# A change to a kernel

A Trainium2 kernel in raw Bass. Each change is traced through the code before it is run; then its result is given, and at the end why.

## The inputs

From the reference program:

~~~python
kernel_name = 'mk_gnn_preln_d4_gnn_r64_4281f3'
~~~

The reference program's inputs, by name, type and shape:

~~~text
x: float32 [100000, 64]
src: int32 [50000]
dst: int32 [50000]
edge_attr_16: float32 [50000, 16]
edge_type_4: int32 [50000]
edge_weight1: float32 [50000, 1]
node_type_2: int32 [100000]
L0_gnn_w1_l: float32 [64, 128]
L0_gnn_w1_r: float32 [64, 128]
L0_gnn_w1_e: float32 [1, 128]
L0_gnn_att1: float32 [8, 16]
L0_gnn_b1: float32 [128]
L0_gnn_w2_l: float32 [128, 128]
L0_gnn_w2_r: float32 [128, 128]
L0_gnn_w2_e: float32 [1, 128]
L0_gnn_att2: float32 [2, 64]
L0_gnn_b2: float32 [64]
L0_gnn_wc: float32 [64, 64]
L0_gnn_bc: float32 [64]
L0_gnn_ln_g: float32 [64]
L0_gnn_ln_b: float32 [64]
L0_gnn_wr: float32 [64, 64]
L0_gnn_br: float32 [64]
L0_gnn_lnr_g: float32 [64]
L0_gnn_lnr_b: float32 [64]
L1_gnn_W: float32 [64, 64]
L1_gnn_a: float32 [1, 128]
L2_gnn_weight: float32 [8, 64, 64]
L2_gnn_w_comp: float32 [16, 8]
L2_gnn_bias: float32 [1, 64]
L3_gnn_W_l: float32 [64, 64]
L3_gnn_b_l: float32 [64]
L3_gnn_W_r: float32 [64, 64]
L3_gnn_b_r: float32 [64]
L3_gnn_W_e: float32 [16, 64]
L3_gnn_att: float32 [4, 16]
L3_gnn_bias: float32 [64]
L3_gnn_gamma: float32 [64]
L3_gnn_beta: float32 [64]
~~~

## The kernel

This version passes the check below. Parts that the changes do not touch are left out, as marked.

~~~python
from contextlib import ExitStack
import concourse.bass as bass
from concourse import mybir
ALU = mybir.AluOpType
ACT = mybir.ActivationFunctionType
F32 = mybir.dt.float32
I32 = mybir.dt.int32
BF16 = mybir.dt.bfloat16
X = mybir.AxisListType.X
P = 128
N, D = 100000, 64
E = 50000
CH = 512
J = CH // P
NCH = -(-E // CH)
EP = NCH * CH
EF = EP // P
# ... lines 18 to 45 left out
def steps(eng, body, last=NIT):
# ... lines 47 to 49 left out
def hold(eng, turn, *waits):
    for sem, value in waits:
        eng.wait_ge(sem, value)
        eng.sem_inc(turn, 1)
def rows(dram, n):
    return dram[bass.ds(n * CH, CH), :].rearrange("(p j) d -> p j d", j=J)
def words(dram, n):
    return dram[bass.ds(n * CH, CH)].rearrange("(p j) -> p j", j=J)
def rows_by(dram, n, per):
    return dram[bass.ds(n * P * per, P * per), :].rearrange("(p j) d -> p j d", j=per)
def words_by(dram, n, per):
    return dram[bass.ds(n * P * per, P * per)].rearrange("(p j) -> p j", j=per)
def rows_of_two(dram, n):
    return dram[bass.ds(n * 2 * CH, 2 * CH), :].rearrange("(u p j) d -> p u j d", u=2, j=J)
def words_of_two(dram, n):
    return dram[bass.ds(n * 2 * CH, 2 * CH)].rearrange("(u p j) -> p u j", u=2, j=J)
def line_of_two(dram, n, parts):
    return dram[bass.ds(n * 2 * CH, 2 * CH)].unsqueeze(0).partition_broadcast(parts)
def by_chunk(dram):
    return dram.rearrange("(n p j) -> p n j", p=P, j=J)
def cols(dram, n):
    return dram[:, bass.ds(n * CH, CH)]
def line(dram, n, parts):
    return dram[bass.ds(n * CH, CH)].unsqueeze(0).partition_broadcast(parts)
def flow(eng, stages, total=NCH, slots=2, looped=True, alike=None):
    stages = [(s[0], s[1], total if len(s) < 3 else s[2]) for s in stages]
    lag = max(s for s, _, _ in stages)
    first = -(-(lag + slots) // slots) * slots
    last = (alike or total) // slots * slots
    if not looped:
        first = last = total
    def step(t):
        for s, fn, chunks in stages:
            n = t - s
            if 0 <= n < chunks:
                fn(n, n % slots, n // slots, n >= slots)
    for t in range(first):
        step(t)
    if looped:
        with eng.Fori(first // slots, last // slots) as i:
            for u in range(slots):
                for s, fn, _ in stages:
                    n = i * slots + (u - s)
                    fn(n, (u - s) % slots, i + (u - s) // slots, True)
    for t in range(last, total + lag):
        step(t)
def later(n, least=1):
    return not isinstance(n, int) or n >= least
def chunks_of(k, slots, total=NCH):
# ... lines 99 to 104 stand in the diff
        self.semaphores = []
        ctx.callback(self.close)
    def close(self):
        if self.semaphores:
            self.nc.clear_and_free_semaphores(self.semaphores)
            self.nc.all_engine_barrier()
    def sb(self, name, shape, dt=F32):
        return self.ctx.enter_context(self.nc.sbuf_tensor(f"{self.tag}_{name}", shape, dt))
    def ps(self, name, shape, dt=F32):
        return self.ctx.enter_context(self.nc.psum_tensor(f"{self.tag}_{name}", shape, dt))
    def sem(self, name):
        self.semaphores.append(self.nc.alloc_semaphore(f"{self.tag}_{name}"))
        return self.semaphores[-1]
    def sems(self, name, n=U):
        return [self.sem(f"{name}{i}") for i in range(n)]
def prologue_block(nc, a, T, C):
    with ExitStack() as ctx:
        m = Mem(nc, ctx, "su")
        dstp = m.sb("dstp", [P, EF], I32)
        dstc = m.sb("dstc", [P, EF], I32)
        dstn = m.sb("dstn", [P, EF], I32)
        ewp = m.sb("ewp", [P, EF])
        etp = m.sb("etp", [P, EF], I32)
        fp = m.sb("fp", [P, EF])
        fc = m.sb("fc", [P, EF])
        fn = m.sb("fn", [P, EF])
        st = m.sb("st", [P, EF])
        keep = m.sb("keep", [P, EF])
        en = m.sb("en", [P, EF])
        t1 = m.sb("t1", [P, EF])
        scat = m.sb("scat", [P, EF], I32)
        scatx = m.sb("scatx", [P, EF], I32)
        t2 = m.sb("t2", [P, EF])
        etf = m.sb("etf", [P, EF])
        pos = m.sb("pos", [P, EF], I32)
        eap = m.sb("eap", [18, EP - E])
        ones = m.sb("ones", [2, CH * 7])
        minus = m.sb("minus", [1, 1])
        beyond = m.sb("beyond", [1, EP - E], I32)
        ewb = [m.sb(f"ewb{i}", [P, EF], BF16) for i in range(3)]
        rest = [m.sb(f"rest{i}", [P, EF]) for i in range(2)]
        pads, loads, stores = m.sem("pads"), m.sem("loads"), m.sem("stores")
        cst, dv, pl = m.sem("cst"), m.sem("dv"), m.sem("pl")
        wl, xlc = m.sem("wl"), m.sem("xlc")
        ab = m.sb("ab", [D, 2, P])
        pi = m.sb("pi", [P, 1], I32)
        p5 = m.sb("p5", [P, 1], I32)
        counted = m.sb("counted", [P, EF], I32)
        s_ab, s_iota, s_p5, s_pe, s_end = (m.sem(x) for x in "ab iota p5 pe end".split())
        pw = m.ps("pw", [P, P])
        pt = m.ps("pt", [D, D])
        pf = m.ps("pf", [P, 2, P])
# ... lines 157 to 171 left out
        bk, bp = m.ps("bk", [P, SF]), m.ps("bp", [P, SF])
# ... lines 173 to 180 left out
        def current_at_turns():
            cur, out = 0, []
            for k in merges:
                if k > inner:
                    out.append(cur)
                    cur = (cur + k - inner) % 2
                    out.append(cur)
# ... lines 188 to 190 left out
        def _(dve):
# ... lines 192 to 202 left out
            for t, v in ((C["ident"], 0.0), (C["att1b"], 0.0),
# ... lines 204 to 244 left out
            def halves(t, d):
                by = t[:, :].rearrange("p (g two d) -> p g two d", two=2, d=d)
# ... lines 247 to 252 left out
            def exchange(cur, d):
                h_ = lambda t: t[:, :].rearrange("p (g d) -> p g d", d=d)
                (ka, kb), (pa, pb) = halves(key[cur], d), halves(pay[cur], d)
                nk, np_ = halves(key[1 - cur], d), halves(pay[1 - cur], d)
                v.tensor_tensor(h_(tmp[0]), ka, kb, ALU.is_gt)
                ch(v.tensor_tensor(h_(tmp[1]), pb, pa, ALU.subtract))
# ... lines 259 to 261 left out
                v.tensor_tensor(np_[0], pa, h_(tmp[2]), ALU.add)
# ... lines 263 to 302 left out
            for name, heads, again in (("att1", 8, 1), ("att2", 2, 1), ("att3", 4, 2)):
                att = C[name + "b"]
                rows_ = att.shape[0]
# ... lines 306 to 313 left out
            v.tensor_copy(C["count"][:, :], counted[:, :])
# ... lines 315 to 323 left out
        def _(pool):
            nc.gpsimd.iota(pos[:, :], [[1, EF]], base=0, channel_multiplier=EF).then_inc(pl, 1)
            pool.wait_ge(pads, 1)
            nc.gpsimd.affine_select(out=C["ident"][:, :], in_=C["ident"][:, :], compare_op=ALU.not_equal, fill=1.0,
# ... lines 328 to 460 left out
        def _(pe):
            pe.wait_ge(s_id, 1)
            for n, cur in enumerate(current_at_turns()):
                pe.wait_ge(s_tq, n + 1)
                for tile_, bank in ((key[cur], bk), (pay[cur], bp))[:2 if n // 2 + 1 == len(turns) else 1]:
                    for b in range(SF // P):
                        last = nc.tensor.transpose(bank[:, b * P:(b + 1) * P], tile_[:, b * P:(b + 1) * P], C["ident"][:, :])
# ... lines 468 to 471 left out
            nc.tensor.transpose(pt[:, :], C["w1"][:, :], C["ident"][0:D, 0:D])
            for q in range(2):
                last = nc.tensor.transpose(pf[:, q, :], C["wflat"][:, q, :, :].rearrange("p c i -> p (c i)"), C["ident"][:, :])
# ... lines 475 to 512 left out
def row_moments(nc, x, bn):
    for g in range(x.shape[1]):
        last = nc.vector.bn_stats(bn[:, g, :], x[:, g, :])
# ... lines 516 to 523 left out
    ch(v.tensor_tensor(b3, b1, b1, ALU.mult))
    ch(v.scalar_tensor_tensor(b1, b3, 16.0, b2, ALU.mult, ALU.add))
    ch(v.tensor_scalar(b3.bitcast(I32), b1.bitcast(I32), -0.5, ROOT_SEED, ALU.mult, ALU.add))
    ch(v.tensor_tensor(b2, b3, b3, ALU.mult))
    ch(v.scalar_tensor_tensor(b1, b2, ROOT_SCALE, b1, ALU.mult, ALU.mult))
    v.scalar_tensor_tensor(b2, b1, ROOT_A[0], b1, ALU.add, ALU.mult)
    ch(v.scalar_tensor_tensor(y, b1, ROOT_B[0], b1, ALU.add, ALU.mult))
    ch(v.scalar_tensor_tensor(b3, b2, ROOT_A[1], b3, ALU.add, ALU.mult))
    ch(v.scalar_tensor_tensor(y, y, ROOT_B[1], b3, ALU.add, ALU.mult))
    v.scalar_tensor_tensor(bias, mean2, -0.5, y, ALU.mult, ALU.mult).then_inc(ready, 1)
def gat_block(nc, a, T, C, tag, H, R, wide):
    with ExitStack() as ctx:
        m = Mem(nc, ctx, tag)
        W = P if wide else D
        SL = 4
        L = 2 if wide else 3
        slots = range(SL)
        NE = 18 if tag == "g" else 9
        xg = [m.sb(f"xg{k}", [P, J, 2, XW if tag == "a" else W]) for k in slots]
        start = [m.sb(f"start{k}", [P, CH]) for k in slots]
        ext = [m.sb(f"ext{k}", [NE, CH], F32 if tag == "g" else BF16) for k in slots]
        hT = [m.sb(f"hT{k}", [P, CH]) for k in slots]
        hT2 = [m.sb(f"hT2{k}", [P, CH]) for k in slots] if wide else None
        zt = [m.sb(f"zt{k}", [R, CH]) for k in slots]
        xl = [m.sb(f"xl{k}", [R, CH]) for k in slots]
        r = [m.sb(f"r{k}", [P, CH + 1]) for k in slots]
        ed = [m.sb(f"ed{k}", [P, 2, CH]) for k in slots]
        ex = [m.sb(f"ex{k}", [P, 2, CH]) for k in slots]
        rp = m.sb("rp", [P, CH])
        both = R < P
        if not both:
            den = [m.sb(f"den{k}", [P, CH]) for k in slots]
        recT = [m.sb(f"recT{k}", [P, J, H]) for k in slots]
        msg = m.sb("msg", [R, CH])
        num = [m.sb(f"num{k}", [P, CH]) for k in slots]
        if wide:
            heads = [m.sb(f"heads{k}", [P, J, H, D]) for k in slots]
        oE = [m.sb(f"oE{k}", [P, J, 2, R] if tag == "g" else [P, J, D if wide else R]) for k in slots]
        if not wide:
            bn = m.sb("bn", [P, J * 2, 6])
            sm = m.sb("sm", [P, 6, J * 2])
            hn = [m.sb(f"hn{k}", [P, J, 2, D]) for k in slots]
        if tag == "a":
            kind = [m.sb(f"kind{k}", [P, 2, J], I32) for k in slots]
            s_gst = m.sems("gst", SL)
        if tag == "g":
            em = [m.sb(f"em{k}", [P, J]) for k in slots]
            s_em = m.sems("em", SL)
# ... lines 572 to 577 stand in the diff
        S = {n: m.sem(n) for n in names.split()}
        block = ctx.enter_context(nc.Block())
        split = lambda t: t.rearrange("r (p j) -> r p j", j=J)
        table = T[{"a": "XL", "b": "H1", "g": "D3"}[tag]]
        NG = 16 * J * 2
        NXST = 16 if tag == "a" else 32
        stored_rows = not wide
        @block.sync
        def _(sp):
            def stored(n, k, q, old):
                if old:
                    hold(sp, S["spturn"], (S["hn"], n - SL + 1))
                sp.dma_start(xb[k][:, :, :, :], rows(T["XSD"], n).rearrange("p j (s d) -> p j s d", s=2)
                             ).then_inc(s_xb[k], 16)
            def extras(n, k, q, old):
                if old:
                    hold(sp, S["spturn"], (S["z"], n - SL + 1))
                src = cols(T["EA" if tag == "g" else "EWP"], n)
                sp.dma_start(ext[k][:, :], src).then_inc(s_ext[k], 16)
            def starts(n, k, q, old):
                if old:
                    hold(sp, S["spturn"], (S["ed"], n - SL + 1))
                sp.dma_start(start[k][:, :], line(T["START"], n, P)).then_inc(s_start[k], 16)
            def masks(n, k, q, old):
                if old:
                    hold(sp, S["spturn"], (S["bs"], n - SL + 1))
                sp.dma_start(em[k][:, :], words(T["ENDM"], n)).then_inc(s_em[k], 16)
            def keep_rows(n, k, q, old):
                hold(sp, S["spturn"], (s_g[k], NG * (q + 1)))
                sp.dma_start(rows(T["XSD"], n).rearrange("p j (s d) -> p j s d", s=2), xg[k][:, :, :, 0:D]
                             ).then_inc(s_xst[k], 16)
            def keep_kinds(n, k, q, old):
                hold(sp, S["spturn"], (S["at"], n + 1))
                for i, name in enumerate(("KSRC", "KDST")):
                    sp.dma_start(words(T[name], n), kind[k][:, i, :]).then_inc(s_gst[k], 16)
            if tag == "a":
                flow(sp, [(1, extras), (1, starts), (2, keep_rows), (3, keep_kinds)], slots=SL)
                for k in slots:
                    sp.wait_ge(s_gst[k], 32 * chunks_of(k, SL))
            elif tag == "b":
                sp.dma_start(by_chunk(T["PSRC"]), C["at"][:, 0, :].rearrange("p (n j) -> p n j", j=J)).then_inc(s_ps, 16)
                flow(sp, [(1, extras), (1, starts)], slots=SL)
                sp.wait_ge(s_ps, 16)
            else:
                flow(sp, [(0, stored), (1, extras), (1, starts), (2, masks)], slots=SL)
        @block.gpsimd
        def _(pool):
            def gather(n, k, q, old):
                if old and wide:
                    hold(pool, S["turn"], (S["hT"], n - SL + 1))
                elif old:
                    hold(pool, S["turn"], (S["hn"], n - SL + 1), (s_xst[k], NXST * q))
                    if tag == "a":
                        hold(pool, S["turn"], (S["at"], n - SL + 1))
# ... lines 632 to 637 left out
            flow(pool, [(0, gather)], slots=SL, looped=False)
        @block.vector
        def _(dve):
# ... lines 641 to 662 left out
            def leaky(n, k, q, old):
                if wide:
# ... lines 665 to 709 left out
            def quotients(n, k, q, old):
# ... lines 711 to 718 left out
                if wide:
# ... lines 720 to 737 left out
            if wide:
                stages = [(L, leaky), (L + 2, quotients), (L + 1, denominator), (L + 1, sums), (L, maximum)]
            else:
                stages = [(L, leaky), (L + 2, quotients), (L + 1, sums), (L, maximum), (L - 2, norm)]
                if not both:
                    stages.insert(2, (L + 1, denominator))
            flow(dve, stages, slots=SL)
# ... lines 745 to 749 left out
        def _(act):
# ... lines 751 to 771 left out
            def turned(n, k, q, old):
# ... lines 773 to 775 left out
                if wide:
                    f(hT2[k][:, :], bT2[:, :], ACT.Copy)
                f(hT[k][:, :], bT[:, :], ACT.Copy).then_inc(S["h"], 1)
            def features(n, k, q, old):
# ... lines 780 to 782 left out
                if wide:
# ... lines 784 to 799 left out
            def results(n, k, q, old):
# ... lines 801 to 806 left out
            if wide:
                stages = [(L - 1, features), (L - 2, turned), (L, exponents), (L + 2, results)]
            else:
                stages = [(L, values), (L, features), (L - 1, normed), (L - 1, turned), (L, exponents), (L + 2, results)]
            flow(act, stages, slots=SL, looped=tag != "a")
# ... lines 812 to 826 left out
        def _(pe):
# ... lines 828 to 831 left out
            def turn(n, k, q, old):
                if wide:
                    pe.wait_ge(s_g[k], NG * (q + 1))
                else:
                    pe.wait_ge(S["hn"], n + 1)
                if later(n):
                    pe.wait_ge(S["h"], n)
                if wide:
                    for j in range(J):
                        tr(split(bT2[:, :])[:, :, j], xg[k][:, j, 1, :], C["ident"][:, :])
                for j in range(J):
                    src = xg[k][:, j, 0, :] if wide else hn[k][:, j, :, :].rearrange("p s d -> p (s d)")
                    last = tr(split(bT[:, :])[:, :, j], src, C["ident"][:, :])
                last.then_inc(S["hT"], 1)
            def project(n, k, q, old):
                pe.wait_ge(s_ext[k], 16 * (q + 1))
                pe.wait_ge(S["h"], n + 1)
                if later(n):
                    pe.wait_ge(S["zt"], n)
                    pe.wait_ge(S["xl"], n)
                wx, hx = (C["wl2"][:, :], hT[k][:, :]) if wide else (wz[0:D, :], hT[k][0:D, :])
                wr, hr = (C["wr2"][:, :], hT2[k][:, :]) if wide else (wz[:, :], hT[k][:, :])
                if tag == "g":
                    mm(bZ[:, :], C["wz3"][:, :], hr, start=True, stop=False)
                    mm(bZ[:, :], we[:, :], ext[k][:, :], start=False, stop=True).then_inc(S["z"], 1)
                    return
                mm(bZ[0:R, :], wr, hr, start=True, stop=False)
                mm(bZ[0:R, :], we[:, :], ext[k][:, :], start=False, stop=True)
                mm(bX[0:R, :], wx, hx, start=True, stop=True).then_inc(S["z"], 1)
            def scores(n, k, q, old):
                hold(pe, S["pturn"], (S["zt"], n + 1))
                if later(n):
                    hold(pe, S["pturn"], (S["ed"], n))
                mm(bS[:, :], att[:, :], zt[k][:, :], start=True, stop=True).then_inc(S["s"], 1)
            def results(n, k, q, old):
                hold(pe, S["pturn"], (S["sum"], n + 1))
                if not both:
                    hold(pe, S["pturn"], (S["den"], n + 1))
                if later(n):
                    hold(pe, S["pturn"], (S["oE"], n))
                for j in range(J):
                    last = tr(bO[:, j * P:(j + 1) * P], split(num[k][:, :])[:, :, j], C["ident"][:, :])
                    if not both:
                        last = tr(bD[:, j * P:(j + 1) * P], split(den[k][:, :])[:, :, j], C["ident"][:, :])
                last.then_inc(S["o"], 1)
            def moments(n, k, q, old):
                hold(pe, S["pturn"], (S["sq"], n + 1), (s_em[k], 16 * (q + 1)))
                for j in range(J):
# ... lines 880 to 891 stand in the diff
        m = Mem(nc, ctx, "m")
        SL = 4
        four, two = range(SL), range(2)
        hr = [m.sb(f"hr{k}", [P, J, D]) for k in four]
        h = [m.sb(f"h{k}", [D + 1, CH]) for k in four]
        g1T = [m.sb(f"g1T{k}", [D + 1, CH]) for k in four]
        bn = m.sb("bn", [P, 2 * J, 6])
        sm = m.sb("sm", [P, 6, 2 * J])
        xn = [[m.sb(f"xn{l}{k}", [P, J, D]) for k in four] for l in two]
# ... lines 901 to 907 stand in the diff
        s_th, s_h = m.sem("th"), m.sem("h")
        s_mm, s_xn, s_sc, s_g, s_bn = ([m.sem(f"{x}{l}") for l in two] for x in "mm xn sc g bn".split())
        s_t, s_gT, s_d1, s_one, s_pturn, s_f, s_chn = (m.sem(x) for x in "t gT d1 one pturn f chn".split())
        s_chs = [m.sem(f"chs{l}") for l in two]
        block = ctx.enter_context(nc.Block())
        gain = (("lng", "lnb"), ("lrg", "lrb"))
        at = [m.sb(f"at{k}", [P, J], I32) for k in four]
        place = [m.sb(f"place{k}", [P, J], I32) for k in four]
        s_at, s_rank, s_rturn, s_spturn = m.sems("at", SL), m.sems("rank", SL), m.sem("rturn"), m.sem("spturn")
        rank = T["RANK"].unsqueeze(1)
        @block.sync
        def _(sp):
            def load(n, k, q, old):
                if old:
                    sp.wait_ge(s_th, n - SL + 1)
                sp.dma_start(hr[k][:, :, :], rows(T["HR"], n)).then_inc(s_hr[k], 16)
                if old:
                    hold(sp, s_spturn, (s_rank[k], 16 * J * q))
                sp.dma_start(at[k][:, :], words(T["EID"], n)).then_inc(s_at[k], 16)
                sp.dma_start(place[k][:, :], words(T["POS"], n)).then_inc(s_at[k], 16)
            flow(sp, [(0, load)], slots=SL)
        @block.gpsimd
        def _(pool):
            def ranks(n, k, q, old):
                hold(pool, s_rturn, (s_at[k], 32 * (q + 1)))
                for j in range(J):
                    nc.gpsimd.indirect_dma_start(rank, bass.IndirectOffsetOnAxis(ap=at[k][:, j:j + 1], axis=0),
                                                 place[k][:, j:j + 1], None).then_inc(s_rank[k], 16)
            flow(pool, [(0, ranks)], slots=SL)
            for k in four:
                pool.wait_ge(s_rank[k], 16 * J * chunks_of(k, SL))
        @block.tensor
        def _(pe):
            pe.wait_ge(s_one, 1)
            def input_turn(n, k, q, old):
                hold(pe, s_pturn, (s_hr[k], 16 * (q + 1)))
                if later(n, 2):
                    hold(pe, s_pturn, (s_h, n - 1))
                for j in range(J):
                    last = nc.tensor.transpose(ph[k % 2][:, j * P:(j + 1) * P], hr[k][:, j, :], C["ident"][:, :])
                last.then_inc(s_th, 1)
            def first(n, k, q, old):
                pe.wait_ge(s_h, n + 1)
                if later(n, 2):
                    pe.wait_ge(s_xn[0], n - 1)
                for j in range(J):
                    last = nc.tensor.matmul(pa[0][k % 2][:, j, :], h[k][:, j * P:(j + 1) * P], C["wca"][:, :],
                                            start=True, stop=True)
                last.then_inc(s_mm[0], 1)
            def turn(n, k, q, old):
                hold(pe, s_pturn, (s_g[0], n + 1))
                if later(n, 2):
                    hold(pe, s_pturn, (s_gT, n - 1))
                for j in range(J):
                    last = nc.tensor.transpose(pt[k % 2][:, j * P:(j + 1) * P], g[0][k][:, j, :], C["ident"][:, :])
                last.then_inc(s_t, 1)
            def second(n, k, q, old):
                pe.wait_ge(s_gT, n + 1)
                if later(n, 2):
                    pe.wait_ge(s_xn[1], n - 1)
                for j in range(J):
# ... lines 969 to 975 stand in the diff
            v.memset(bn[:, :, :], 1.0)
            for k in four:
                v.memset(h[k][D:D + 1, :], 1.0)
                last = v.memset(g1T[k][D:D + 1, :], 1.0)
            last.then_inc(s_one, 1)
            dve.wait_ge(s_one, 1)
            chn = Chain(dve, s_chn, LN_OPS)
            gains = [Chain(dve, s_chs[l], 1) for l in two]
            def moments(l):
                def fn(n, k, q, old):
                    dve.wait_ge(s_mm[l], n + 1)
                    row_moments(nc, pa[l][k % 2], bn[:, l * J:(l + 1) * J, :]).then_inc(s_bn[l], 1)
                    dve.wait_ge(s_bn[l], n + 1)
                return fn
            def factors(n, k, q, old):
                chn.at(n)
                whole = not isinstance(n, int)
                if later(n):
                    dve.wait_ge(s_xn[0], n if whole else min(n, NCH))
                if later(n, 4):
                    dve.wait_ge(s_xn[1], n - 3)
                norm_factors(nc, chn, bn, sm, s_f)
                chn.done()
            def scale(l):
                gb, bb = (C[x][:, :].unsqueeze(1).to_broadcast([P, J, D]) for x in gain[l])
                def fn(n, k, q, old):
                    gains[l].at(n)
                    dve.wait_ge(s_xn[l], n + 1)
                    if old:
                        dve.wait_ge(s_g[l], n - SL + 1)
                    gains[l](v.tensor_tensor(xs[l][k][:, :, :], xn[l][k][:, :, :], gb, ALU.mult))
                    v.tensor_tensor(xs[l][k][:, :, :], xs[l][k][:, :, :], bb, ALU.add).then_inc(s_sc[l], 1)
                    gains[l].done()
                return fn
            def add(n, k, q, old):
                dve.wait_ge(s_g[1], n + 1)
                if old:
                    dve.wait_ge(s_st[k], 16 * q)
                v.tensor_tensor(d1[k][:, :, :], g[0][k][:, :, :], g[1][k][:, :, :], ALU.add).then_inc(s_d1, 1)
            flow(dve, [(2, factors, NCH + 3), (3, scale(0)), (6, scale(1)), (7, add), (1, moments(0)), (4, moments(1))],
                 slots=SL)
        @block.scalar
        def _(act):
            f = nc.scalar.activation
            def inputs(n, k, q, old):
                act.wait_ge(s_th, n + 1)
                if old:
                    act.wait_ge(s_mm[0], n - SL + 1)
                f(h[k][0:D, :], ph[k % 2][:, :], ACT.Relu, bias=C["b2"][:, 0:1], scale=0.5).then_inc(s_h, 1)
            def normed(l):
                def fn(n, k, q, old):
# ... lines 1027 to 1029 left out
                    for j in range(J):
                        last = f(xn[l][k][:, j, :], pa[l][k % 2][:, j, :], ACT.Identity,
# ... lines 1032 to 1049 left out
            flow(act, [(4, gelu(0)), (7, gelu(1)), (4, turned), (2, normed(0)), (5, normed(1)), (7, store), (0, inputs)],
# ... lines 1051 to 1053 left out
def logit_block(nc, T, C):
    with ExitStack() as ctx:
        m = Mem(nc, ctx, "l")
        SL = 4
        K = 8
        NB = EP // (P * K)
        slots = range(SL)
# ... lines 1061 to 1070 left out
        s_xs, s_f, s_hn, s_e, s_ch, s_che, s_turn = (m.sem(x) for x in "xs f hn e ch che turn".split())
# ... lines 1072 to 1074 left out
        def _(sp):
# ... lines 1076 to 1084 left out
            flow(sp, [(0, load)], total=NB, slots=SL)
        @block.gpsimd
        def _(pool):
# ... lines 1088 to 1095 left out
            flow(pool, [(0, gather)], total=NB, slots=SL)
        @block.vector
        def _(dve):
# ... lines 1099 to 1128 left out
            flow(dve, [(3, logits), (1, norm)], total=NB, slots=SL)
        @block.scalar
        def _(act):
# ... lines 1132 to 1146 left out
            flow(act, [(3, store), (1, normed)], total=NB, slots=SL)
# ... lines 1148 to 1150 left out
def pairs_block(nc, T, C, e):
    with ExitStack() as ctx:
# ... lines 1153 to 1159 left out
        prow = m.ps("prow", [1, 2, P])
        pcol = m.ps("pcol", [P, 1])
# ... lines 1162 to 1168 left out
        def _(pe):
            pe.wait_ge(s_col, 1)
            for q in range(2):
                last = nc.tensor.transpose(prow[:, q, :], col[:, q:q + 1], C["ident"][:, :])
            last.then_inc(s_row, 1)
            pe.wait_ge(s_carry, 1)
            nc.tensor.transpose(pcol[:, :], carry[:, 1:P + 1], C["ident"][0:1, 0:1]).then_inc(s_cin, 1)
# ... lines 1176 to 1199 left out
def permute_block(nc, T, C, tag, index, value, out):
    with ExitStack() as ctx:
        m = Mem(nc, ctx, tag)
        SL = 4
# ... lines 1204 to 1207 left out
        sums = m.ps("sums", [P, EF])
# ... lines 1209 to 1214 left out
        def _(dve):
# ... lines 1216 to 1224 left out
            for c in range(EF):
# ... lines 1226 to 1228 left out
                v.tensor_scalar(lhs[k][:, :], C["count"][:, 0:P], part[:, c:c + 1], None, ALU.is_equal)
                v.tensor_scalar(rhs[k][:, :], C["count"][:, :], col[:, c:c + 1], value[:, c:c + 1],
# ... lines 1231 to 1239 left out
def softmax_block(nc, T, C, se, al):
    with ExitStack() as ctx:
        m = Mem(nc, ctx, "sx")
        full = lambda t: t.rearrange("(p f) -> p f", f=EF)
        names = "kp kc kn first last nfirst nlast r mx ex den a b"
# ... lines 1245 to 1250 left out
        prow = m.ps("prow", [1, 2, P])
        pcol = m.ps("pcol", [P, 1])
# ... lines 1253 to 1260 left out
        def _(pe):
            for n in range(4):
                pe.wait_ge(s_up, 2 * n + 1)
                for q in range(2):
                    last = nc.tensor.transpose(prow[:, q, :], col[:, q:q + 1], C["ident"][:, :])
# ... lines 1266 to 1268 left out
                nc.tensor.transpose(pcol[:, :], carry[:, lo:lo + P], C["ident"][0:1, 0:1]).then_inc(s_pe, 1)
# ... lines 1270 to 1274 left out
        def _(dve):
# ... lines 1276 to 1281 left out
            v.tensor_scalar(B["first"][:, :], B["nfirst"][:, :], -1.0, BIG, ALU.add, ALU.mult)
            ch(v.tensor_scalar(B["last"][:, :], B["nlast"][:, :], -1.0, BIG, ALU.add, ALU.mult))
# ... lines 1284 to 1293 left out
                v.memset(carry[:, :], empty)
                ch(v.tensor_copy(row[:, :, :], prow[:, :, :]))
                body, st, gate = carry[:, 1:P + 1], row[:, 0, :], row[:, 1, :]
                if back:
                    body, st, gate = body[:, ::-1], st[:, ::-1], gate[:, ::-1]
                v.tensor_tensor_scan(body, gate, st, empty, op0, op1).then_inc(s_up, 1)
                dve.wait_ge(s_pe, 2 * n + 2)
                ch(v.tensor_copy(cin[:, :], pcol[:, :]))
                ch(v.tensor_tensor_scan(rev(out), rev(d0), rev(d1), cin[:, 0:1], op0, op1))
            scan(B["r"], B["first"], B["se"], ALU.add, ALU.max, -BIG, False)
            scan(B["mx"], B["last"], B["r"], ALU.add, ALU.max, -BIG, True)
            v.tensor_tensor(B["b"][:, :], B["se"][:, :], B["mx"][:, :], ALU.subtract).then_inc(s_ex, 1)
            dve.wait_ge(s_exd, 1)
            scan(B["r"], B["nfirst"], B["ex"], ALU.mult, ALU.add, 0.0, False)
            ch(v.tensor_tensor(B["a"][:, :], B["r"][:, :], B["nlast"][:, :], ALU.mult))
            ch(v.tensor_tensor(B["a"][:, :], B["r"][:, :], B["a"][:, :], ALU.subtract))
            scan(B["den"], B["nlast"], B["a"], ALU.mult, ALU.add, 0.0, True)
            ch(v.tensor_scalar(B["den"][:, :], B["den"][:, :], 1.0, None, ALU.max))
            ch(v.reciprocal(B["b"][:, :], B["den"][:, :]))
            v.tensor_tensor(B["al"][:, :], B["ex"][:, :], B["b"][:, :], ALU.mult).then_inc(s_st, 1)
def weigh_edges(nc, T, C):
    with ExitStack() as ctx:
        m = Mem(nc, ctx, "w")
        e, se, sa, al = (m.sb(x, [P, EF]) for x in "e se sa al".split())
        s_st = m.sem("st")
        pairs_block(nc, T, C, e)
        permute_block(nc, T, C, "ps", "RANK", e, se)
        softmax_block(nc, T, C, se, sa)
        permute_block(nc, T, C, "pb", "EID", sa, al)
        with nc.Block() as block:
            @block.sync
            def _(sp):
                sp.dma_start(T["AL"].rearrange("(p f) -> p f", f=EF), al[:, :]).then_inc(s_st, 16)
                sp.wait_ge(s_st, 16)
def mix_block(nc, T, C):
    with ExitStack() as ctx:
        m = Mem(nc, ctx, "e")
        SL = 4
        four = range(SL)
        hs = [m.sb(f"hs{k}", [P, J, D]) for k in four]
        al = [m.sb(f"al{k}", [P, J]) for k in four]
        kp = [m.sb(f"kp{k}", [D, CH]) for k in four]
        dd = [m.sb(f"dd{k}", [P, J, D]) for k in four]
        mg = [m.sb(f"mg{k}", [P, J, D]) for k in four]
        ag = [m.sb(f"ag{k}", [D, CH]) for k in four]
        ng = [m.sb(f"ng{k}", [P, J, D]) for k in four]
        ex = [m.sb(f"ex{k}", [P, J, D]) for k in four]
        t = [m.sb(f"t{k}", [P, J, D]) for k in four]
# ... lines 1342 to 1347 stand in the diff
        block = ctx.enter_context(nc.Block())
        split = lambda t: t.rearrange("r (p j) -> r p j", j=J)
        @block.sync
        def _(sp):
            def load(n, k, q, old):
                if old:
                    sp.wait_ge(s_o, n - SL + 1)
                for dst, src in ((hs[k][:, :, :], rows(T["HS"], n)), (al[k][:, :], words(T["AL"], n)),
                                 (kp[k][:, :], line(T["KEEP"], n, D)), (dd[k][:, :, :], rows(T["D1"], n))):
                    sp.dma_start(dst, src).then_inc(s_ld[k], 16)
            flow(sp, [(0, load)], slots=SL)
        @block.vector
        def _(dve):
            v = nc.vector
            ch = Chain(dve, s_ch, 1)
            for k in four:
                last = v.memset(ag[k][:, :], 0.0)
            last.then_inc(s_clear, 1)
            dve.wait_ge(s_clear, 1)
            def product(n, k, q, old):
                dve.wait_ge(s_ld[k], 64 * (q + 1))
                if old:
                    dve.wait_ge(s_t, n - SL + 1)
                v.tensor_tensor(mg[k][:, :, :], hs[k][:, :, :], bcast(al[k][:, :], D), ALU.mult).then_inc(s_mg, 1)
            def sums(n, k, q, old):
                dve.wait_ge(s_t, n + 1)
                if later(n):
                    dve.wait_ge(s_ag, n)
                if old:
                    dve.wait_ge(s_w, n - SL + 1)
                v.tensor_tensor_scan(ag[k][:, :], kp[k][:, :], pt[k % 2][:, :], ag[(k - 1) % SL][:, CH - 1:CH],
                                     ALU.mult, ALU.add).then_inc(s_ag, 1)
            def negative(n, k, q, old):
                dve.wait_ge(s_w, n + 1)
                v.tensor_scalar(ng[k][:, :, :], pw[k][:, :, :], 0.0, None, ALU.min).then_inc(s_ng, 1)
            def result(n, k, q, old):
                ch.at(n)
                dve.wait_ge(s_ex, n + 1)
                ch(v.scalar_tensor_tensor(t[k][:, :, :], pw[k][:, :, :], 0.0, ex[k][:, :, :], ALU.max, ALU.add))
                if old:
                    dve.wait_ge(s_st[k], 16 * q)
                v.scalar_tensor_tensor(o[k][:, :, :], t[k][:, :, :], -1.0, dd[k][:, :, :], ALU.add, ALU.add
                                       ).then_inc(s_o, 1)
                ch.done()
            flow(dve, [(4, result), (2, sums), (1, product), (3, negative)], slots=SL)
        @block.tensor
        def _(pe):
            def turn(n, k, q, old):
                hold(pe, s_pturn, (s_mg, n + 1))
                if later(n, 2):
                    hold(pe, s_pturn, (s_ag, n - 1))
                for j in range(J):
                    last = nc.tensor.transpose(split(pt[k % 2][:, :])[:, :, j], mg[k][:, j, :], C["ident"][:, :])
                last.then_inc(s_t, 1)
            def project(n, k, q, old):
                pe.wait_ge(s_ag, n + 1)
                if old:
                    pe.wait_ge(s_o, n - SL + 1)
                for j in range(J):
# ... lines 1407 to 1413 stand in the diff
                act.wait_ge(s_ng, n + 1)
                nc.scalar.activation(ex[k][:, :, :], ng[k][:, :, :], ACT.Exp).then_inc(s_ex, 1)
            def store(n, k, q, old):
                act.wait_ge(s_o, n + 1)
                act.dma_start(rows(T["D2"], n), o[k][:, :, :]).then_inc(s_st[k], 16)
            flow(act, [(4, store), (3, exponents)], slots=SL)
            for k in four:
                act.wait_ge(s_st[k], 16 * chunks_of(k, SL))
            act.dma_start(T["D2"][SENT:SENT + 1, :], T["D1"][SENT:SENT + 1, :]).then_inc(s_st[0], 16)
            act.wait_ge(s_st[0], 16 * chunks_of(0, SL) + 16)
def relation_block(nc, T, C):
    with ExitStack() as ctx:
        m = Mem(nc, ctx, "f")
        SL = 4
        NB = NCH // 2
        G = 2 * J
        four, two = range(SL), range(2)
        dg = [m.sb(f"dg{k}", [P, 2, J, D]) for k in four]
        xb = [m.sb(f"xb{k}", [P, 2, J, D]) for k in four]
        ks = [m.sb(f"ks{k}", [P, 2, J]) for k in four]
        xs = [m.sb(f"xs{k}", [P, 2, J, D]) for k in four]
        hn = [m.sb(f"hn{k}", [P, 2, J, 2, D]) for k in four]
        hT = [m.sb(f"hT{k}", [P, 2, CH]) for k in two]
        rl = [m.sb(f"rl{k}", [P, 2, CH]) for k in two]
        kp = [m.sb(f"kp{k}", [D, 2, CH]) for k in two]
        d2 = [m.sb(f"d2{k}", [P, 2, J, D]) for k in two]
        d2b = m.sb("d2b", [P, 2, J, D])
        sel = [[[m.sb(f"sel{k}{u}{g}", [P, CH]) for g in two] for u in two] for k in two]
        ag = [m.sb(f"ag{k}", [D, 2, CH]) for k in two]
        o = [m.sb(f"o{k}", [P, 2, J, D]) for k in two]
        srow = m.sb("srow", [1, D])
        bn = m.sb("bn", [P, G, 6])
        sm = m.sb("sm", [P, 6, G])
        by_kind = m.sb("bykind", [P, 2, 2, G])
        b_turn = m.ps("turn", [P, CH])
        b_v = [[m.ps(f"v{u}{g}", [P, CH]) for g in two] for u in two]
        b_m = [m.ps(f"m{u}", [P, CH]) for u in two]
        b_back = m.ps("back", [P, 2, J, D])
        s_g, s_xb = (m.sems(x, SL) for x in "g xb".split())
        s_rl, s_kp, s_d2, s_st = (m.sems(x, 2) for x in "rl kp d2 st".split())
        s_xs, s_n, s_f, s_hn, s_t, s_h, s_v, s_sel, s_m, s_ag, s_b, s_o, s_ch, s_cho, s_turn, s_end, s_pturn = (
            m.sem(x) for x in "xs n f hn t h v sel m ag b o ch cho turn end pturn".split())
        block = ctx.enter_context(nc.Block())
        split = lambda t: t.rearrange("r (p j) -> r p j", j=J)
        counted = lambda n, k, q: 2 * q + k // 2 + 1
        @block.sync
        def _(sp):
            def load(n, k, q, old):
                if old:
                    sp.wait_ge(s_f, n - SL + 1)
                for u in two:
# ... lines 1465 to 1478 left out
            flow(sp, [(0, load), (4, before), (3, keeps), (2, relations)], total=NB, slots=SL)
        @block.gpsimd
        def _(pool):
            def gather(n, k, q, old):
                if old:
                    hold(pool, s_turn, (s_xs, n - SL + 1))
                for u in two:
# ... lines 1486 to 1490 left out
            flow(pool, [(0, gather)], total=NB, slots=SL, looped=False)
        @block.vector
        def _(dve):
            v = nc.vector
            for k in two:
# ... lines 1496 to 1518 left out
            def select(n, k, q, old):
                dve.wait_ge(s_rl[k % 2], 16 * counted(n, k, q))
                for u in two:
                    if later(n, 2):
                        dve.wait_ge(s_m, 2 * (n - 2) + u + 1)
                    for g in two:
# ... lines 1525 to 1527 left out
            def sums(n, k, q, old):
# ... lines 1529 to 1531 left out
                for u in two:
# ... lines 1533 to 1549 left out
            flow(dve, [(5, result), (3, select), (4, sums), (1, norm)], total=NB, slots=SL)
        @block.tensor
        def _(pe):
            def turn(n, k, q, old):
                hold(pe, s_pturn, (s_hn, n + 1))
                for u in two:
                    if u or later(n):
                        hold(pe, s_pturn, (s_h, 2 * n + u))
                    for j in range(J):
                        last = nc.tensor.transpose(split(b_turn[:, :])[:, :, j],
                                                   hn[k][:, u, j, :, :].rearrange("p c d -> p (c d)"), C["ident"][:, :])
                    last.then_inc(s_t, 1)
            def vectors(n, k, u):
                pe.wait_ge(s_h, 2 * n + u + 1)
                for g in two:
# ... lines 1565 to 1567 left out
            def compose(n, k, u):
                if later(n):
                    pe.wait_ge(s_ag, 2 * (n - 1) + u + 1)
                for g in two:
# ... lines 1572 to 1575 left out
            def turn_back(n, k, q, old):
# ... lines 1577 to 1579 left out
                for u in two:
                    for j in range(J):
                        last = nc.tensor.transpose(b_back[:, u, j, :], split(ag[k % 2][:, u, :])[:, :, j],
                                                   C["ident"][0:D, 0:D])
                last.then_inc(s_b, 1)
            first_half, second_half = ((lambda n, k, q, old, fn=fn, u=u: fn(n, k, u)) for fn, u in ((vectors, 0), (vectors, 1)))
            first_sum, second_sum = ((lambda n, k, q, old, u=u: compose(n, k, u)) for u in two)
            flow(pe, [(3, first_half), (4, first_sum), (3, second_half), (4, second_sum), (2, turn), (4, turn_back)],
                 total=NB, slots=SL)
        @block.scalar
        def _(act):
            f = nc.scalar.activation
            def normed(n, k, q, old):
# ... lines 1593 to 1595 left out
                for g in range(G):
                    for c in two:
# ... lines 1598 to 1600 left out
            def turned(n, k, q, old):
                for u in two:
# ... lines 1603 to 1609 left out
            flow(act, [(2, turned), (1, normed), (5, store)], total=NB, slots=SL)
            for k in two:
# ... lines 1612 to 1630 left out
def batch_block(nc, T, C):
    with ExitStack() as ctx:
        m = Mem(nc, ctx, "bn")
        t = m.sb("t", [P, 6, D])
        ps = m.ps("ps", [P, 2 * D])
# ... lines 1636 to 1638 left out
        def _(pe):
            nc.tensor.matmul(ps[:, :], C["bsum"][:, :], C["ident"][:, :], start=True, stop=True).then_inc(s_pe, 1)
        @block.vector
        def _(dve):
# ... lines 1643 to 1647 left out
            v.tensor_scalar(mean, ps[:, 0:D], 1.0 / N, None, ALU.mult)
            ch(v.tensor_scalar(ex2, ps[:, D:2 * D], 1.0 / N, EPS, ALU.mult, ALU.add))
# ... lines 1650 to 1661 left out
def finish_block(nc, a, T, out, C):
# ... lines 1663 to 1666 left out
    NT = NF + 1
    SL = 3
# ... lines 1669 to 1671 left out
    first = [NCH * s // NT for s in range(NT + 1)]
    of_step = lambda s: (first[s], first[s + 1])
    step_of = lambda c: max(s for s in range(NT) if first[s] <= c)
    WIDE = max(first[s + 1] - first[s] for s in range(NT))
    with ExitStack() as ctx:
        m = Mem(nc, ctx, "n")
        slots = range(SL)
# ... lines 1679 to 1688 left out
        s_ends, s_need, s_x3, s_f, s_h, s_t, s_gl, s_y, s_ch, s_to, s_cho, s_go, s_yo, s_stored, s_turn = (
            m.sem(q) for q in "ends need x3 f h t gl y ch to cho go yo stored turn".split())
# ... lines 1691 to 1831 left out
def program(nc, a, out):
    T = {}
    def table(name, shape, dt=F32):
        T[name] = nc.dram_tensor(f"t_{name}", shape, dt, kind="Internal").ap()
# ... lines 1836 to 1853 left out
    with ExitStack() as ctx:
        m = Mem(nc, ctx, "c")
        C = {name: m.sb(name, shape) for name, shape in (
            ("ident", [P, P]), ("att1r", [P, P]), ("att2r", [P, P]), ("att3r", [D, P]), ("att1b", [P, 8]),
# ... lines 1858 to 1864 left out
            ("relp", [P, 2]), ("same", [P, EF]), ("count", [P, EF]), ("c3row", [1, D]), ("c3", [P, D]), ("k1", [P, D]), ("k0", [P, D]), ("bl3", [D, 1]), ("bsum", [P, P]))}
# ... lines 1866 to 1880 left out
def kernel(**inputs):
# ... lines 1882 to 1893 left out
    for name in _INS:
        v = _np.ascontiguousarray(inputs[name])
        arrays[f"in_{name}"] = v
        args[name] = nc.dram_tensor(f"in_{name}", v.shape, _mybir.dt.from_np(v.dtype), kind="ExternalInput").ap()
# ... lines 1898 to 1900 left out
    return r.results[0]["out"]
~~~

## The check

Each version is built for the chip and then run in the instruction-level simulator with its race detector on. The run must end, and the outputs must be finite and agree with the reference within bounds. A version can fail by a data race, a semaphore race, a deadlock, NaN or inf, wrong values, a read of memory that it has not written, or a refusal by the build. The simulator fills memory that was never written with NaN and refuses most reads of bytes that still belong to an earlier tile. The race detector takes semaphore waits and drains, with what follows from them, as order. Queue order serves between TensorE's matmuls and transposes, except in the row-tile case below; on another engine it does not order a compute instruction's write after an earlier compute instruction's read, whatever the distance. It also counts as data races, when nothing orders them, two engines on one PSUM bank and 32-partition quadrant, reads included; two matmuls from different row tiles of one tiling mode into one bank and quadrant; and two Pool instructions in which different Q7 cores both read or both write the same 16 partitions, the cores being counted from each operand's start partition. A wait on an engine's compute instruction covers its earlier compute instructions. Most reads of SBUF or PSUM bytes last written under another tensor's name are refused, padding included.

## Change 1, to the kernel above

~~~diff
--- before.py
+++ after.py
@@ -99,6 +99,11 @@
     return len(range(k, total, slots))
 def bcast(ap, n):
     return ap.unsqueeze(2).to_broadcast([ap.shape[0], ap.shape[1], n])
+FILL = EF
+def busy_work(nc, C, spare, times=1):
+    for _ in range(times):
+        last = nc.tensor.matmul(spare, C["ident"][:, :], C["count"][:, 0:spare.shape[1]], start=True, stop=True)
+    return last
 class Mem:
     def __init__(self, nc, ctx, tag):
         self.nc, self.ctx, self.tag = nc, ctx, tag
@@ -572,6 +577,7 @@
             bB = m.ps("bankB", [P, 1])
             xb = [m.sb(f"xb{k}", [P, J, 2, D]) for k in slots]
         bT, bT2, bZ, bX, bS, bD, bO = (m.ps(f"bank{b}", [P, CH]) for b in range(7))
+        bF = m.ps("fill", [P, CH]) if wide else bT2
         s_g, s_xb, s_ext, s_start, s_st, s_xst = (m.sems(x, SL) for x in "g xb ext start st xst".split())
         s_ps = m.sem("ps")
         names = "sq bs bc ln hn hT h z zs zt xl s ed ex den rec sum o div oE turn pturn spturn clear chz ch1 ch3 ch4 tail at"
@@ -880,12 +886,16 @@
                     last = mm(bB[:, :], oE[k][:, j, :, :].rearrange("p s r -> p (s r)"), em[k][:, j:j + 1],
                               start=isinstance(n, int) and n == 0 and j == 0, stop=isinstance(n, int) and n == NCH - 1 and j == J - 1)
                 last.then_inc(S["bs"], 1)
+            def fill(n, k, q, old):
+                busy_work(nc, C, bF[:, 0:FILL])
             if wide:
-                stages = [(L, scores), (L - 1, project), (L - 2, turn), (L + 1, results)]
+                stages = [(L, scores), (L - 1, project), (L, fill), (L - 2, turn), (L + 1, results)]
+            elif tag == "a":
+                stages = [(L, project), (L, fill), (L, scores), (L - 1, turn), (L, fill), (L + 1, results)]
             else:
-                stages = [(L, project), (L, scores), (L - 1, turn), (L + 1, results)]
-            if tag == "g":
-                stages.append((L + 3, moments))
+                stages = [(L, project), (L, fill), (L, scores), (L, fill), (L - 1, turn), (L, fill), (L + 1, results),
+                          (L, fill), (L + 3, moments)]
+            busy_work(nc, C, bF[:, 0:FILL], 10)
             flow(pe, stages, slots=SL)
 def mlp_block(nc, T, C):
     with ExitStack() as ctx:
@@ -901,7 +911,9 @@
         xs = [[m.sb(f"xs{l}{k}", [P, J, D]) for k in four] for l in two]
         g = [[m.sb(f"g{l}{k}", [P, J, D]) for k in four] for l in two]
         d1 = [m.sb(f"d1{k}", [P, J, D]) for k in four]
-        pa = [[m.ps(f"pa{l}{b}", [P, J, D]) for b in two] for l in two]
+        banks = [[m.ps(f"pa{l}{b}", [P, 2 * J, D]) for b in two] for l in two]
+        pa = [[banks[l][b][:, 0:J, :] for b in two] for l in two]
+        spare = banks[0][0][:, J:2 * J, :].rearrange("p j d -> p (j d)")
         pt = [m.ps(f"pt{b}", [D, CH]) for b in two]
         ph = [m.ps(f"ph{b}", [D, CH]) for b in two]
         s_hr, s_st = m.sems("hr", SL), m.sems("st", SL)
@@ -969,7 +981,10 @@
                     last = nc.tensor.matmul(pa[1][k % 2][:, j, :], g1T[k][:, j * P:(j + 1) * P], C["wra"][:, :],
                                             start=True, stop=True)
                 last.then_inc(s_mm[1], 1)
-            flow(pe, [(1, first), (4, turn), (4, second), (0, input_turn)], slots=SL)
+            def fill(n, k, q, old):
+                busy_work(nc, C, spare)
+            busy_work(nc, C, spare, 16)
+            flow(pe, [(1, first), (1, fill), (4, turn), (1, fill), (4, second), (1, fill), (0, input_turn), (1, fill)], slots=SL)
         @block.vector
         def _(dve):
             v = nc.vector
@@ -1342,6 +1357,7 @@
         o = [m.sb(f"o{k}", [P, J, D]) for k in four]
         pt = [m.ps(f"pt{b}", [D, CH]) for b in range(2)]
         pw = [m.ps(f"pw{k}", [P, J, D]) for k in four]
+        b_fill = m.ps("fill", [P, CH])
         s_ld, s_st = m.sems("ld", SL), m.sems("st", SL)
         s_mg, s_t, s_ag, s_w, s_ng, s_ex, s_o, s_ch, s_clear, s_pturn = (
             m.sem(x) for x in "mg t ag w ng ex o ch clear pturn".split())
@@ -1407,7 +1423,10 @@
                     last = nc.tensor.matmul(pw[k][:, j, :], split(ag[k][:, :])[:, :, j], C["w1t"][:, :],
                                             start=True, stop=True)
                 last.then_inc(s_w, 1)
-            flow(pe, [(1, turn), (2, project)], slots=SL)
+            def fill(n, k, q, old):
+                busy_work(nc, C, b_fill[:, 0:FILL])
+            busy_work(nc, C, b_fill[:, 0:FILL], 10)
+            flow(pe, [(1, turn), (2, project), (2, fill)], slots=SL)
         @block.scalar
         def _(act):
             def exponents(n, k, q, old):
~~~

### Trace

1. The diff, hunk by hunk.
 - Hunk 1 adds `FILL = EF` and `busy_work`, a matmul of `C["ident"]` with `C["count"][:, 0:w]` into `spare`, `start=True, stop=True`, with no semaphore.
 - Hunk 2 (`gat_block`) adds `bF`: a new PSUM tensor `fill` when `wide`, otherwise the existing `bT2`.
 - Hunk 3 adds `fill` stages to the three PE stage lists and ten fills before `flow`.
 - Hunk 4 (`mlp_block`) widens each `pa` tensor to `[P, 2 * J, D]`, makes `pa` the lower half, and takes `spare` from the upper half of `banks[0][0]`.
 - Hunk 5 adds a `fill` after each of the four PE stages there, and 16 fills at the start.
 - Hunk 6 (`mix_block`) adds PSUM tensor `b_fill`. Hunk 7 adds one fill stage and ten initial fills.

2. Shapes and operands of `busy_work`. With E = 50000 and CH = 512, NCH = 98, EP = 50176 and EF = 392. `count` is declared `("count", [P, EF])`, so `0:392` and `0:256` are both in bounds. The stationary operand is `ident`, [128, 128], in SBUF; the moving operand is [128, 392] or [128, 256] in SBUF; the output is PSUM fp32 of at most 1568 bytes per partition, inside one 2 KiB bank. These are legal for TensorE. The operands are full K = 128 and M = 128.

3. Who writes the operands? The prologue has `v.tensor_copy(C["count"][:, :], counted[:, :])`, over all 392 columns, and `ident` is filled by a memset and `affine_select` there. Both live in the outer `Mem` "c", so the name stays the same. In the printed code the later uses of `count` (in `permute_block`) are reads. The order of blocks in `program` is left out, but `ident` is needed by the PE blocks of `gat_block`, `mlp_block` and `mix_block`, so the prologue precedes them. No unwritten read shows.

4. PSUM space in `gat_block`. The line `bT, bT2, bZ, bX, bS, bD, bO` makes 7 banks of [128, 512] fp32, 2 KiB each. Tag "g" adds `bB`, the eighth, and it is not wide: its `stages` use the non-wide form with `moments`, and the wide list never includes that stage. The wide variant adds `fill` instead, again 8. The sum fits the 8 banks.

5. Does anything else use `bT2` when not `wide`? The printed uses are `tr(split(bT2[:, :])...)` under `if wide:` and `f(hT2[k][:, :], bT2[:, :], ACT.Copy)` under `if wide:`. Some ACT and DVE lines are left out, so a hidden use cannot be excluded, but nothing printed reads it. With no reader, the fill is a write of a private bank by TensorE alone, and successive fills are ordered by the queue.

6. Could fills in `gat_block` clear accumulation bits of an open group? `start=True` clears `has_written` over the bank it writes; the Trainium skill's PSUM page limits the zero region to that one bank and the written quadrants. `bB` accumulates over all 98 chunks in another bank, and the `bZ` pair `start=True, stop=False` then `start=False` sits in its own bank too. The clearing does not reach them.

7. Do the added stages alter `flow`? In `gat_block` the lag is still the largest of the existing stages (L + 2 never appears on PE; L + 1, or L + 3 for "g"), and `fill` has L. `fill` takes `(n, k, q, old)` and neither waits nor increments, so no semaphore count moves and no deadlock can come from it. The `hold` sequence on `pturn` is unchanged.

8. `mlp_block`, space. `banks` holds 4 tensors of 2·4·64 = 512 fp32 = 2048 bytes, one bank each. With `pt` × 2 and `ph` × 2, [64, 512] each, the total is 8 banks. It fits. `spare` is columns 256 to 511 of `banks[0][0]`, and `pa[0][0]` is columns 0 to 255 of the same bank, so bytes do not overlap.

9. Does `spare` nevertheless share a bank with data another engine reads? Yes: `pa[0][0]` is read by DVE in `row_moments(nc, pa[l][k % 2], ...)` and by ACT in `f(xn[l][k][:, j, :], pa[l][k % 2][:, j, :], ACT.Identity,`. All use 128 partitions, so all four quadrants are common. The skill's PSUM page says that a TensorE write against a VectorE or ScalarE access in one bank and quadrant collides even at disjoint columns, and the check counts such a pair as a race.

10. Is there an order between them? First trips of PE, list `[(1, first), (1, fill), (4, turn), (1, fill), (4, second), (1, fill), (0, input_turn), (1, fill)]`:
 - After the 16 initial fills, t = 0 runs only `input_turn(0)`, which increments `s_th`.
 - t = 1: `first(0)` waits `pe.wait_ge(s_h, n + 1)` = 1, writes `pa[0][0]`, and the last matmul does `.then_inc(s_mm[0], 1)`. Then `fill(0)` writes `spare` with no wait. `turn` and `second` (n = -3) are skipped, so two further fills follow directly; then `input_turn(1)` and a fourth fill.
 - DVE `moments(0)`, n = 0, waits `dve.wait_ge(s_mm[l], n + 1)` = 1 and issues four `bn_stats` on `pa[0][0]`.
 The wait covers `first(0)` and earlier fills. The fill after it carries no increment that DVE could await, and PE awaits nothing from DVE before it. So fill and `bn_stats` are unordered.

11. Could an existing wait in the neighbourhood order them by accident? `first` has `pe.wait_ge(s_xn[0], n - 1)` only for n ≥ 2, and it comes before `first(2)`, after the fills of t = 1. `input_turn(1)` holds only on `s_hr` and takes no `s_h` wait at n = 1. Neither precedes the three fills after `first(0)`. The suspicion stands, with the first pair at chunk 0.

12. Middle and last trips. At an even n, say 50, `first(50)` is followed by `fill` in the same way while DVE and ACT read bank `banks[0][0]` for chunk 50. At odd n, 51, `first(51)` waits `s_xn[0]` ≥ 50, that is chunks 0 to 49 only, so fills after it can still meet ACT's reads of chunk 50. At n = 97, the last chunk, the bank is `banks[0][1]`, but chunk 96's reads can still be open. The fault recurs through the loop.

13. Do the fills also harm values? `pa[0]` matmuls each use `start=True, stop=True`, so no partial sum is lost by cleared bits, and the bytes are disjoint. In the race detector's terms the fault is the bank conflict, not arithmetic.

14. `mix_block`. `pt` takes 2 banks, `pw` at most 4 and `b_fill` [128, 512] one, at most 7. No printed line reads `b_fill`; only TensorE writes it. The stage (2, fill) matches the lag of `project`, and no semaphore changes. This place closes.

15. Weighing. The gat and mix fills have banks that no printed line lets another engine touch. The MLP fill puts TensorE writes into the bank that DVE and ACT are reading, with no wait in either direction, from chunk 0 onward and on every schedule. The forecast is a data race reported in `mlp_block`, a PSUM bank conflict between the fill after `first(0)` and `bn_stats` on `pa[0][0]`.

Verdict before the run: it fails with a data race (chance of passing: 4 in 100).

### Result

The version failed with a data race.

~~~text
PsumBankConflict: PSUM bank conflict (core 0): DVE READ(m_pa00) and the earlier PE WRITE(m_pa00) both use PSUM bank 0, partitions 0-31, and nothing orders them: the earlier instruction is PE instruction #3943 and engine DVE is only synchronized with PE instructions through #3935.
Prior Instruction I-14418 :  PE Matmult out=[dt.float32@m_pa00_set+256:[[512, 128], [1, 256]]] in=[dt.float32@c_count_set:[[392, 128], [1, 256]], dt.float32@c_ident_set:[[128, 128], [1, 128]]] start_tensor_calc=True stop_tensor_calc=True tile_size=(128, 128) tile_position=(0, 0) 
Current Instruction I-14876 : DVE BNStats wait:S[m_mm0]>=1 out=[dt.float32@m_bn_set:[[48, 128], [1, 6]]] in=[dt.float32@m_pa00_set:[[512, 128], [1, 64]]] 
~~~

## Trying a fix

Steps 9 and 10 found it: PE #3943 writes `m_pa00` at +256, bank 0, while the `BNStats` waiting for `m_mm0` >= 1 is covered only through PE #3935. The fill needs quadrants no other engine reads; `pt` leaves partitions 64-127 free, whereas all eight banks are taken.

~~~diff
--- before.py
+++ after.py
@@ -103,5 +103,5 @@
 def busy_work(nc, C, spare, times=1):
     for _ in range(times):
-        last = nc.tensor.matmul(spare, C["ident"][:, :], C["count"][:, 0:spare.shape[1]], start=True, stop=True)
+        last = nc.tensor.matmul(spare, C["ident"][:, 0:spare.shape[0]], C["count"][:, 0:spare.shape[1]], start=True, stop=True)
     return last
 class Mem:
@@ -912,8 +912,8 @@
         g = [[m.sb(f"g{l}{k}", [P, J, D]) for k in four] for l in two]
         d1 = [m.sb(f"d1{k}", [P, J, D]) for k in four]
-        banks = [[m.ps(f"pa{l}{b}", [P, 2 * J, D]) for b in two] for l in two]
-        pa = [[banks[l][b][:, 0:J, :] for b in two] for l in two]
-        spare = banks[0][0][:, J:2 * J, :].rearrange("p j d -> p (j d)")
-        pt = [m.ps(f"pt{b}", [D, CH]) for b in two]
+        pa = [[m.ps(f"pa{l}{b}", [P, J, D]) for b in two] for l in two]
+        banks = [m.ps(f"pt{b}", [P, CH]) for b in two]
+        pt = [banks[b][0:D, :] for b in two]
+        spare = banks[0][D:P, 0:J * D]
         ph = [m.ps(f"ph{b}", [D, CH]) for b in two]
         s_hr, s_st = m.sems("hr", SL), m.sems("st", SL)
~~~

The fill now writes partitions 64-127 of `pt0`, while the transposes and their reader use partitions 0-63, so no quadrant is shared between engines, and `start=True` clears bits only in the fill's own quadrants. The bank total stays eight. The rows remain 0-127, so no second row tile appears. The new risk is a 64-column matmul whose output starts at partition 64, which the build has to place in the right column tile; that seems likely to work. Chance of passing: 86 in 100.

The patched version passed the check.

The run confirms that the check accepts MLP fills in partitions 64-127 of `pt0`; the patched version was not run on a chip. The patch cures the fault, since no other engine touches those quadrants. All MLP fills keep their places, counts and 256 columns, and no wait is added. Given up are half of each one's output partitions. The printed lines show no other place to mend.

## Why change 1 failed

The deciding rule is stated by the check and by the Trainium skill's PSUM page: two engines may not use one bank and 32-partition quadrant unordered, even at disjoint columns. The page measured accesses in different quadrants of one bank as clean.

A chip can be harmed where the two overlap in time: the page reports `PSUM_COLLISION` for overlapping TensorE writes and VectorE reads.

Before the change, the `pa` tensors were written only by matmuls covered by `s_mm` and `s_xn`.

The trace in hindsight. The forecast of the trace was right, and steps 9 and 10 decided it. The message has a pair of the kind they describe, though its fill need not be the first one after `first(0)`.

Recounted: four fills at t = 1, four `bn_stats`, 2048 bytes per bank, chunk 97 in `banks[0][1]`. Read literally, step 10's "PE awaits nothing from DVE before it" overlooks `pe.wait_ge(s_one, 1)`, a wait on DVE's memsets; those come before every `bn_stats`, so the conclusion stands.

Step 5 (`bT2` when not `wide`) rested partly on left-out lines, and step 3 on the unseen order in `program`. The patched version keeps those fills, which settles both for the check only.

To carry over. When a change adds TensorE writes to PSUM, check the bank and 32-partition quadrant of the target, not only its bytes: free columns are not free in a bank and quadrant that VectorE or ScalarE reads or writes with nothing to order the two.
